# A change to a kernel

A Trainium2 kernel in raw Bass. Each change is traced through the code before it is run; then its result is given, and at the end why.

## The inputs

From the reference program:

~~~python
kernel_name = 'mk_adj_ffn_d1_adj_r2_e188a3'
~~~

The reference program's inputs, by name, type and shape:

~~~text
x: float32 [3327, 128]
adj: float32 [3327, 3327]
L0_gnn_gat_W: float32 [3, 128, 128]
L0_gnn_gat_a: float32 [3, 256, 1]
L0_gnn_edge_Wih: float32 [384, 128]
L0_gnn_edge_Whh: float32 [384, 128]
L0_gnn_edge_bih: float32 [384]
L0_gnn_edge_bhh: float32 [384]
L0_gnn_node_Wih: float32 [384, 128]
L0_gnn_node_Whh: float32 [384, 128]
L0_gnn_node_bih: float32 [384]
L0_gnn_node_bhh: float32 [384]
L0_ffn_gamma: float32 [128]
L0_ffn_beta: float32 [128]
L0_ffn_Wr: float32 [128, 8]
L0_ffn_br: float32 [8]
L0_ffn_W1: float32 [8, 128, 256]
L0_ffn_b1: float32 [8, 256]
L0_ffn_W2: float32 [8, 256, 128]
L0_ffn_b2: float32 [8, 128]
~~~

## The kernel

This version passes the check below. Parts that the changes do not touch are left out, as marked.

~~~python
from contextlib import ExitStack
import concourse.bass as bass
from concourse import mybir
import numpy as np
N = 3327
H = 128
HEADS = 3
TILES = -(-N // 128)
NP = TILES * 128
CHUNK = 512
CHUNKS = [(c, min(CHUNK, NP - c)) for c in range(0, NP, CHUNK)]
PARTS = ((0, 12), (12, TILES))
THIRDS = ((0, 8), (8, 16), (16, TILES))
SLOT = 8
ROWS = 3
SLOTS = 4
ALPHA = 0.2
NEG_INF = -9e15
LOWEST = -3e38
EPS = 1e-5
E = 8
HID = 256
HALVES = HID // 128
BLOCK = 416
BLOCKS = NP // BLOCK
SCORES = 2 * HEADS
STAT = 3
UW = 32
HE = H + SCORES + HEADS
GROWS = STAT * E
FREE = 2
def host_constants():
    ident = np.eye(128, dtype=np.float32)
# ... lines 34 to 44 left out
    iota = np.tile(np.arange(-E, 0, dtype=np.float32), (128, 1))
    return ident, sum_parts, pick_score, pick_expert, iota
class InOrder:
    def __init__(self, engine, semaphore):
        self.engine, self.semaphore, self.value = engine, semaphore, 0
    def done(self, instruction):
        instruction.then_inc(self.semaphore, 1)
        self.value = self.value + 1
        self.engine.wait_ge(self.semaphore, self.value)
GRU = {
# ... lines 55 to 59 left out
START = 10
def signalled(who, g, steps, back=0):
    each = GRU[who] if who == "settled" else len(GRU[who])
    return g * each + (START + steps - back * each)
def apart(engine, waits):
    engine.sem_inc(waits, 1)
def tiles_by_four(engine, first, end, body):
    rounds = (end - first) // SLOTS
    with engine.Fori(0, rounds) as p:
        for k in range(SLOTS):
            body(SLOTS * p + (first + k), k)
    for t in range(first + rounds * SLOTS, end):
        body(t, t % SLOTS)
class Steps:
    def __init__(self, engine, who, g, own=None):
        self.engine, self.who, self.g, self.own = engine, who, g, own
        self.signals, self.chain = [], 0
    def after(self, semaphore, who, name, back=0):
        self.engine.wait_ge(semaphore, signalled(who, self.g, GRU[who].index(name) + 1, back))
    def step(self, instruction, semaphore, name):
        self.signals.append(name)
        instruction.then_inc(semaphore, 1)
    def settled(self, instruction):
        self.chain += 1
        instruction.then_inc(self.own, 1)
        self.engine.wait_ge(self.own, signalled("settled", self.g, self.chain))
    def end(self):
        assert self.signals == GRU[self.who], self.signals
        assert self.own is None or self.chain == GRU["settled"], self.chain
def graph_layer_kernel(nc, x, x_t, adj_rows, adj_cols, diag, ident_in, sum_parts_in, pick_score_in,
# ... lines 90 to 93 left out
    ALU = mybir.AluOpType
    ACT = mybir.ActivationFunctionType
    AX = mybir.AxisListType
    ctx = ExitStack()
    with ctx:
        def sb(name, shape, dt=f32):
            return ctx.enter_context(nc.sbuf_tensor(name, shape, dt))
        def sem(name):
            return ctx.enter_context(nc.semaphore(name))
        psum = ctx.enter_context(nc.psum_tensor("psum", [128, 8 * 512], f32))
        bank = [psum[:, b * 512:(b + 1) * 512] for b in range(8)]
# ... lines 105 to 111 left out
        h_tile = sb("h_tile", [128, 2, HE])
        u_tile = sb("u_tile", [128, SLOTS, 2 * UW], bf16)
        node_w = sb("node_w", [128, 2, 3 * H])
        u_parts = sb("u_parts", [128, TILES, 2 * UW], bf16)
        ident = sb("ident", [128, 128])
# ... lines 117 to 136 left out
        NU = TILES * SCORES
# ... lines 138 to 145 left out
        masks = work[:, 0:SLOTS * CHUNK].bitcast(bf16).rearrange("p (b m c) -> p b m c", b=SLOTS, m=2)
# ... lines 147 to 150 left out
        RING = 2 * SLOT + 2
# ... lines 152 to 156 left out
        def carve(buffer, widths):
            views, at = [], 0
            for width in widths:
                views.append(buffer[:, at:at + width])
                at += width
            assert at <= buffer.shape[-1], (at, buffer.shape)
            return views
        (x_feat, xn, w1_f, w2_f) = carve(
            big[:, 0:RING * CHUNK + 2 * HEADS * CHUNK], [NP, NP, E * HID, E * HID])
# ... lines 166 to 175 left out
        (gw_f, bias_in_f, bias_f, gamma_sb, beta_sb, wr_sb, br_bc, b1_f, b2_sb, iota) = carve(
            u_parts[:, :, :].rearrange("p t c -> p (t c)").bitcast(f32),
            [HEADS * H, 12, 6, 1, 1, E, E, E * HALVES, H, E])
# ... lines 179 to 183 left out
        x_nm = heads[:, 2, :].rearrange("p (t f) -> p t f", f=H)
        RW = TILES * E
        (logit, rest, hot1, hot2, spare_f, gate, gbf_f, gparts_f, small_f) = (
            v for v in carve(work[:, 0:4096], [RW] * 6 + [RW // 2, STAT * RW, 6 * TILES]))
        logit, rest, hot1, hot2, picked, gate = (
            v.rearrange("p (t e) -> p t e", e=E) for v in (logit, rest, hot1, hot2, spare_f, gate))
        gbf = gbf_f.bitcast(bf16).rearrange("p (t e) -> p t e", e=E)
        gparts = gparts_f.rearrange("p (t q e) -> p t q e", q=STAT, e=E)
        first, second, where, gap, w_first, w_second = (small_f[:, k * TILES:(k + 1) * TILES] for k in range(6))
        act_f = work[:, 4096:4096 + 4 * BLOCK]
        act_h = act_f.rearrange("p (b a n) -> p b a n", b=2, a=HALVES)
        prod_h = heads[:, 0, 0:4 * BLOCK].rearrange("p (b a n) -> p b a n", b=2, a=HALVES)
        y_sb = heads[:, 1, 0:2 * BLOCK].rearrange("p (b n) -> p b n", b=2)
        x_in, small_in, gatw_in, consts = sem("x_in"), sem("small_in"), sem("gatw_in"), sem("consts")
        dve_order, pool_order = sem("dve_order"), sem("pool_order")
        h_ready, ht_psum, ht_ready = sem("h_ready"), sem("ht_psum"), sem("ht_ready")
        var_ready, root_ready = sem("var_ready"), sem("root_ready")
        v_psum, v_ready, u_clear, u_psum, u_ready = (sem(n) for n in (
            "v_psum", "v_ready", "u_clear", "u_psum", "u_ready"))
        a_in = [sem("a_in0"), sem("a_in1")]
        a_clear, a_tile, a_mask, a_used, a_sums, a_kept = (sem(f"a_{n}") for n in (
            "clear", "tile", "mask", "used", "sums", "kept"))
        s_psum, s_scaled, s_ready, s_stored = sem("s_psum"), sem("s_scaled"), sem("s_ready"), sem("s_stored")
        b_psum, b_ready, c_psum, c_ready, f_ready = (sem("b_psum"), sem("b_ready"), sem("c_psum"),
                                                     sem("c_ready"), sem("f_ready"))
        PATHS = ("plain", "signed")
        r_in = [sem(f"r_in{i}") for i in range(ROWS)]
        r_in_signed, r_free_signed = sem("r_in_signed"), sem("r_free_signed")
        r_max, r_exp, r_order = ({v: sem(f"{n}_{v}") for v in PATHS} for n in ("r_max", "r_exp", "r_order"))
        q_ready = sem("q_ready")
        h_in = [sem(f"h_in{i}") for i in range(3)]
        h_clear, h_copied, h_used, h_sums, h_kept = (sem(f"h_{n}") for n in (
            "clear", "copied", "used", "sums", "kept"))
        rows_done = sem("rows_done")
        k_ready, k_psum, k_rows, k_stored = (sem(f"k_{n}") for n in ("ready", "psum", "rows", "stored"))
        k_in = [sem("k_in0"), sem("k_in1")]
        d_stored, d_in = sem("d_stored"), sem("d_in")
        g_in = [sem(f"g_in{i}") for i in range(3)]
        g_y, g_e, g_w, g_mm, g_sums, g_kept = (sem("g_y"), sem("g_e"), sem("g_w"), sem("g_mm"),
                                               sem("g_sums"), sem("g_kept"))
        g_clear, g_relu, g_order_dve, g_tile = (sem(f"g_{n}") for n in ("clear", "relu", "order_dve", "tile"))
        early_in, pick_in, late_in, t_ready = sem("early_in"), sem("pick_in"), sem("late_in"), sem("t_ready")
        dense_in = sem("dense_in")
        by_pe, by_act, by_dve, dense_order = sem("by_pe"), sem("by_act"), sem("by_dve"), sem("dense_order")
        n_turned, n_normed, n_back, n_input = (sem(f"n_{n}") for n in ("turned", "normed", "back", "input"))
        l_psum, l_gap, l_weights, l_parts, l_turned, l_gates, l_rows = (
            sem(f"l_{n}") for n in ("psum", "gap", "weights", "parts", "turned", "gates", "rows"))
        m_hid, m_gate, m_act, m_prod, m_used, m_y, m_out = (
            sem(f"m_{n}") for n in ("hid", "gate", "act", "prod", "used", "y", "out"))
        m_stored = [sem("m_stored0"), sem("m_stored1")]
        dve_waits, pool_waits = sem("dve_waits"), sem("pool_waits")
        NCH = len(CHUNKS)
        EARLY_LOADS = 16
        parities = range(2)
        GROUPS = [(q, range(4 * q, min(4 * q + 4, TILES))) for q in range(-(-TILES // 4))]
        def stretches(c):
            for third, (t0, t1) in enumerate(THIRDS):
                yield t0, t0 + SLOT, (3 * c + third) % 2 * SLOT
            yield THIRDS[2][0] + SLOT, TILES, 2 * SLOT
        block = ctx.enter_context(nc.Block())
        @block.sync
        def _(sp):
# ... lines 246 to 250 left out
            for i in range(HEADS):
                sp.dma_start(att_vec[:, i, :], gat_a[i].rearrange("(s p) o -> p (s o)", p=128),
                             allow_slow_non_contiguous=True).then_inc(gatw_in, 16)
            for c, (c0, w) in enumerate(CHUNKS):
                for part, (t0, t1) in enumerate(PARTS):
                    if c > 0:
                        sp.wait_ge(a_used, TILES * (c - 1) + t1 + SLOTS)
                    src = adj_cols[t0 * 128:t1 * 128, c0:c0 + w].rearrange("(t p) c -> p t c", p=128)
                    sp.dma_start(cols[:, t0:t1, 0:w], src).then_inc(a_in[part], 16)
            def load_third(c, third, to, used, credit, loaded):
                c0, w = CHUNKS[c]
                t0, t1 = THIRDS[third]
                n = 3 * c + third
                if n >= 2:
                    sp.wait_ge(used, TILES * ((n - 2) // 3) + THIRDS[(n - 2) % 3][1] + credit)
                for a, b, at in ((t0, t0 + SLOT, n % 2 * SLOT), (t0 + SLOT, t1, 2 * SLOT)):
                    if a < b:
                        sp.dma_start(to[:, at:at + b - a, 0:w], adj_cols[a * 128:b * 128, c0:c0 + w]
                                     .rearrange("(t p) c -> p t c", p=128)).then_inc(loaded[third], 16)
            sp.wait_ge(a_used, TILES * NCH + SLOTS)
            for t in range(2):
                sp.dma_start(row[t], adj_rows[t * 128:(t + 1) * 128, :]).then_inc(r_in[t], 16)
# ... lines 273 to 313 left out
            for dst, src in early:
                sp.dma_start(dst, src, allow_slow_non_contiguous=True).then_inc(early_in, 16)
            sp.wait_ge(rows_done, 1)
            sp.dma_start(wih_e, edge_wih_t).then_inc(early_in, 16)
            sp.dma_start(whh_e, edge_whh_t).then_inc(early_in, 16)
            def to_all(k, i0, out, first, end):
                return sp.dma_start(out[:, :, first:end],
                                    stats_dram[i0:i0 + HEADS, first:end].partition_broadcast(128)).then_inc(k, 16)
# ... lines 322 to 324 left out
            for c, (c0, w) in enumerate(CHUNKS):
                for third, (t0, t1) in enumerate(THIRDS):
# ... lines 327 to 338 left out
                    load_third(c, third, ring, g_w, SLOTS, g_in)
            sp.wait_ge(g_w, TILES * NCH + SLOTS)
            for dst, src in ((x_feat, x_t), (diag_bc, diag.partition_broadcast(128))):
                sp.dma_start(dst, src).then_inc(late_in, 16)
            sp.wait_ge(g_mm, TILES * NCH + FREE)
            sp.dma_start(pick32[0:32, :, :], pick_expert_in).then_inc(pick_in, 16)
            sp.dma_start(w1_sb, w1.rearrange("e d f -> d e f")).then_inc(dense_in, 16)
            sp.dma_start(w2_sb, w2.rearrange("e (a p) d -> p e a d", p=128)).then_inc(dense_in, 16)
            with sp.Fori(0, BLOCKS // 2) as g:
                for b in parities:
                    sp.wait_ge(m_out, 2 * g + b + 1 + FREE)
                    sp.dma_start(out_t[:, bass.ds((2 * g + b) * BLOCK, BLOCK)], y_sb[:, b, :])\
                        .then_inc(m_stored[b], 16)
# ... lines 352 to 354 left out
        def _(pool):
# ... lines 356 to 358 left out
            nc.gpsimd.affine_select(out=off_diag[:, :], in_=off_diag[:, :], compare_op=ALU.not_equal,
                                    fill=0.0, base=0, pattern=[[-1, 128]], channel_multiplier=1)\
                .then_inc(consts, 1)
            def clear_diagonal(c, t, tile):
                c0, w = CHUNKS[c]
                if c0 <= t * 128 < c0 + w:
                    crossed = tile[:, t * 128 - c0:t * 128 - c0 + 128]
                    order.done(nc.gpsimd.affine_select(
                        out=crossed, in_=crossed, compare_op=ALU.not_equal, fill=0.0, base=0,
                        pattern=[[-1, 128]], channel_multiplier=1))
            pool.wait_ge(u_ready, 1)
            for c, (c0, w) in enumerate(CHUNKS):
                for part, (t0, t1) in enumerate(PARTS):
                    pool.wait_ge(a_in[part], 16 * (c + 1))
                    for t in range(t0, t1):
                        clear_diagonal(c, t, cols[:, t, :])
                    nc.gpsimd.nop().then_inc(a_clear, 1)
                    def copy_vectors(t, k):
                        n = TILES * c
                        pool.wait_ge(a_used, t + (n + 1))
                        nc.gpsimd.tensor_copy(u_tile[:, (n + k) % SLOTS, :],
                                              u_parts[:, bass.ds(t, 1), :].squeeze(1)).then_inc(a_tile, 1)
                    tiles_by_four(pool, t0, t1, copy_vectors)
            def feed(to, loaded, cleared, used, copied):
                for c in range(NCH):
                    for third, (t0, t1) in enumerate(THIRDS):
                        at = (3 * c + third) % 2 * SLOT
                        pool.wait_ge(loaded[third], (32 if third == 2 else 16) * (c + 1))
                        for t in range(t0, t1):
                            clear_diagonal(c, t, to[:, at + t - t0 if t < t0 + SLOT else SLOT + t - t0, :])
                        nc.gpsimd.nop().then_inc(cleared, 1)
                        with pool.Fori(0, (t1 - t0) // 2) as p:
                            for b in parities:
                                t = 2 * p + (t0 + b)
                                pool.wait_ge(used, TILES * c + 1 + t)
                                nc.gpsimd.tensor_copy(h_tile[:, b, 0:H], h[:, bass.ds(t, 1), 0:H].squeeze(1))\
                                    .then_inc(copied, 1)
            pool.wait_ge(h_ready, len(GROUPS))
            feed(ring_h, h_in, h_clear, h_used, h_copied)
            pool.wait_ge(h_used, TILES * NCH + FREE)
            feed(ring, g_in, g_clear, g_mm, g_tile)
        @block.scalar
        def _(act):
            def root(k):
                act.wait_ge(var_ready, k + 1)
                nc.scalar.activation(stats[:, 1, :], stats[:, 0, :], ACT.Sqrt).then_inc(root_ready, 1)
            root(0)
            for q in range(-(-TILES // 4)):
                n = min(4, TILES - 4 * q) * 128
                act.wait_ge(ht_psum, q + 1)
                nc.scalar.activation(h_t[:, q * 512:q * 512 + n], bank[q % 2][:, 0:n], ACT.Copy)\
                    .then_inc(ht_ready, 1)
            for c in range(NCH + 1):
                if c < NCH:
                    c0, w = CHUNKS[c]
                    act.wait_ge(a_sums, c + 1)
                    nc.scalar.activation(score_parts[:, c0:c0 + w], bank[c % 2][0:32, 0:w], ACT.Copy)\
                        .then_inc(a_kept, 1)
                    act.wait_ge(s_psum, c + 1)
                    if c >= 2:
                        act.wait_ge(s_ready, c - 1)
                    nc.scalar.activation(scaled[:, c % 2, 0:w], bank[2 + c % 2][0:32, 0:w], ACT.Copy,
                                         scale=ALPHA).then_inc(s_scaled, 1)
                if c >= 1:
                    c0, w = CHUNKS[c - 1]
                    for i in range(HEADS):
                        q = HEADS * (c - 1) + i
                        act.wait_ge(b_psum, q + 1)
# ... lines 427 to 430 left out
            def denominators_plain():
                nc.scalar.nop().then_inc(r_exp["plain"], HEADS + 1)
                with act.Fori(0, TILES // 2) as p:
                    for b in parities:
# ... lines 435 to 443 left out
            def denominators_signed():
                nc.scalar.nop().then_inc(r_exp["signed"], FREE)
                for head in range(HEADS):
                    with act.Fori(0, TILES // 2) as p:
                        for b in parities:
                            act.wait_ge(r_max["signed"], 2 * p + (TILES * head + b + 1))
                            nc.scalar.activation(masked[b], masked[b], ACT.Exp,
                                                 bias=neg_max[:, head, bass.ds(2 * p + b, 1)],
                                                 accum_out=denom[:, head, bass.ds(2 * p + b, 1)])\
                                .then_inc(r_exp["signed"], 1)
                act.wait_ge(r_exp["signed"], HEADS * TILES + FREE)
            with act.If(signed > 0):
                denominators_signed()
            with act.Else():
                denominators_plain()
            nc.scalar.nop().then_inc(rows_done, 1)
            act.wait_ge(k_psum, 1)
            nc.scalar.activation(by_row[:, 0, :], bank[7][0:HEADS * TILES, 0:128], ACT.Copy, scale=-1.0)\
# ... lines 462 to 468 left out
            LAST = HEADS - 1
            def exponentials(v):
                for c, (c0, w) in enumerate(CHUNKS):
                    if v == "signed":
                        with act.Fori(0, TILES) as t:
                            act.wait_ge(g_y, t + (TILES * c + 1))
                            place = wexp[:, 0:2, :, 0:w].rearrange("p b i c -> p (b i) c")
                            nc.scalar.activation(place, place, ACT.Exp, scale=-1.0).then_inc(g_e, 1)
                        continue
                    def tile(t, k):
                        n = TILES * c
                        slot = (n + k) % SLOTS
                        place = wexp[:, slot, LAST, 0:w]
                        act.wait_ge(g_w, t + (n + 1))
                        nc.scalar.activation(place, rowbuf[:, LAST, c0:c0 + w], ACT.Relu,
                                             bias=h[:, bass.ds(t, 1), H + SCORES + LAST]).then_inc(g_relu, 1)
                        act.wait_ge(g_y, t + (n + 1))
                        both = wexp[:, slot, 0:LAST, 0:w]
                        nc.scalar.activation(both, both, ACT.Exp, scale=-1.0)
                        act.wait_ge(g_relu, t + (n + 1))
                        nc.scalar.activation(place, place, ACT.Exp, scale=-1.0).then_inc(g_e, 1)
                    if c < 2:
                        act.wait_ge(k_in[c], 16)
# ... lines 492 to 543 left out
        def _(dve):
# ... lines 545 to 562 left out
                def inverse_root():
                    nc.vector.tensor_scalar(value, variance, EPS, None, ALU.add).then_inc(var_ready, 1)
                    roots.append(1)
                    dve.wait_ge(root_ready, len(roots))
                    order.done(nc.vector.reciprocal(inv, inv))
                    order.done(nc.vector.tensor_tensor(spare, inv, inv, ALU.mult))
                    order.done(nc.vector.tensor_tensor(spare, spare, value, ALU.mult))
                    order.done(nc.vector.tensor_scalar(spare, spare, -0.5, 1.5, ALU.mult, ALU.add))
                    order.done(nc.vector.tensor_tensor(inv, inv, spare, ALU.mult))
# ... lines 572 to 605 left out
                    def make_masks(t, k):
                        n = TILES * c
                        place = (n + k) % SLOTS
                        dve.wait_ge(a_used, t + (n + 1))
                        tile = cols[:, bass.ds(t, 1), 0:w].squeeze(1)
                        nc.vector.tensor_scalar(masks[:, place, 0, 0:w], tile, 0.0, None, ALU.is_gt)
                        nc.vector.tensor_scalar(masks[:, place, 1, 0:w], tile, 0.0, None, ALU.is_lt)\
                            .then_inc(a_mask, 1)
# ... lines 614 to 632 left out
            def maxima_plain():
                step = r_order["plain"]
                nc.vector.nop().then_inc(r_max["plain"], ROWS * HEADS)
                EACH = 6
                def clear_row(p, j):
                    b, turn = j % ROWS, j // ROWS
                    dve.wait_ge(r_in[b], 32 * p + 16 * (turn + 1))
                    crossed = row[b][:, bass.ds((EACH * p + j) * 128, 128)]
                    nc.vector.tensor_tensor(crossed, crossed, off_diag[:, :], ALU.mult).then_inc(step, 1)
                def mask_row(p, j):
                    b = j % ROWS
                    dve.wait_ge(step, 2 * EACH * p + (2 * j + 1))
                    nc.vector.tensor_scalar(row[b], row[b], 0.0, -NEG_INF, ALU.is_le, ALU.mult).then_inc(step, 1)
                def take(p, j, last=False):
                    ahead = (p, j + 1) if j < EACH - 1 else (p + 1, 0)
                    dve.wait_ge(step, 2 * EACH * p + (2 * j + 2))
# ... lines 649 to 667 left out
            def maxima_signed():
                step = r_order["signed"]
                nc.vector.nop().then_inc(r_free_signed, 1)
                EACH = 7
                for head in range(HEADS):
# ... lines 673 to 705 left out
                                                    row_max[:, 2:3], -1.0, None, ALU.mult)\
                                .then_inc(r_max["signed"], 1)
            with dve.If(signed > 0):
                maxima_signed()
                dve.wait_ge(r_max["signed"], HEADS * TILES)
            with dve.Else():
                maxima_plain()
            dve.wait_ge(rows_done, 1)
            order.done(nc.vector.tensor_scalar(inv_denom[:, :, :], denom[:, :, :], float(HEADS), None, ALU.mult))
            nc.vector.reciprocal(inv_denom[:, :, :], inv_denom[:, :, :]).then_inc(k_ready, 1)
            def keep(c):
                c0, w = CHUNKS[c]
                dve.wait_ge(g_sums, c + 1)
                if c == 0:
                    dve.wait_ge(d_in, 16)
                for i in range(HEADS):
                    nc.vector.tensor_tensor(heads[:, i, c0:c0 + w], heads[:, i, c0:c0 + w],
                                            bank[3 * (c % 2) + i][:, 0:w], ALU.mult).then_inc(g_kept, 1)
            def products_signed():
                nc.vector.nop().then_inc(g_w, SLOTS)
                for c, (c0, w) in enumerate(CHUNKS):
                    if c < 2:
                        dve.wait_ge(k_in[c], 16)
                    for first, end, at in stretches(c):
                        dve.wait_ge(g_clear, 3 * c + min(first // SLOT, 2) + 1)
                        with dve.Fori(0, end - first) as p:
                            n, t = TILES * c + first, p + first
                            for s in parities:
                                for i in range(HEADS):
                                    last = nc.vector.tensor_scalar(
                                        wexp[:, s, i, 0:w], rowbuf[:, i, c0:c0 + w],
                                        h[:, bass.ds(t, 1), H + HEADS * s + i], 0.0, ALU.subtract, ALU.max)
                            last.then_inc(g_y, 1)
                            dve.wait_ge(g_e, p + (n + 1))
                            dve.wait_ge(g_mm, p + (n + 2))
                            for s, part in enumerate((ALU.max, ALU.min)):
                                for i in range(HEADS):
# ... lines 743 to 747 left out
                            nc.vector.tensor_tensor(wadj[:, 0, :, 0:w], wadj[:, 0, :, 0:w],
                                                    wadj[:, 1, :, 0:w], ALU.add).then_inc(g_w, 1)
                    keep(c)
            def products_plain():
                nc.vector.nop().then_inc(g_w, SLOTS)
                def distance(c, t, k):
                    c0, w = CHUNKS[c]
                    n = TILES * c
                    dve.wait_ge(g_w, t + (n + 1))
                    for i in range(HEADS - 1):
                        last = nc.vector.tensor_scalar(wexp[:, (n + k) % SLOTS, i, 0:w], rowbuf[:, i, c0:c0 + w],
                                                       h[:, bass.ds(t, 1), H + i], 0.0, ALU.subtract, ALU.max)
                    last.then_inc(g_y, 1)
                def product(c, t, k, place):
                    c0, w = CHUNKS[c]
                    n = TILES * c
                    dve.wait_ge(g_e, t + (n + 1))
                    dve.wait_ge(g_mm, t + (n + 1))
                    nc.vector.tensor_tensor(wadj[:, k % 2, :, 0:w], wexp[:, (n + k) % SLOTS, :, 0:w],
                                            ring[:, bass.ds(place, 1), 0:w].broadcast_to([128, HEADS, w]),
                                            ALU.mult).then_inc(g_w, 1)
                dve.wait_ge(k_in[0], 16)
                distance(0, 0, 0)
                for c in range(NCH):
                    for first, end, at in stretches(c):
                        dve.wait_ge(g_clear, 3 * c + min(first // SLOT, 2) + 1)
                        if end - first < SLOTS:
                            for t in range(first, end):
# ... lines 776 to 793 left out
            for c in range(2):
                nc.vector.tensor_tensor(bias[:, c, :], bias_in[:, 2 * c, :], bias_in[:, 2 * c + 1, :], ALU.add)\
                    .then_inc(t_ready, 1)
            nc.vector.nop().then_inc(by_dve, START)
            nc.vector.nop().then_inc(dense_order, START)
            with dve.Fori(0, BLOCKS // 2) as gg:
                for b in parities:
# ... lines 801 to 803 left out
                    def candidate(gru, reset, bank_in, bank_hn, name):
                        at.settled(nc.vector.scalar_tensor_tensor(
                            out=reset, in0=bank_hn[:, 0:BLOCK], scalar=bias_in[:, 2 * gru + 1, 2:3], in1=reset,
                            op0=ALU.add, op1=ALU.mult))
                        at.step(nc.vector.scalar_tensor_tensor(
                            out=reset, in0=bank_in[:, 0:BLOCK], scalar=bias_in[:, 2 * gru, 2:3], in1=reset,
                            op0=ALU.add, op1=ALU.add), by_dve, name + " candidate")
                    def mix(out, update, cand, name):
                        at.after(by_act, "act", name + " tanh")
                        at.settled(nc.vector.tensor_tensor(out, h_t[:, here], cand, ALU.subtract))
                        at.settled(nc.vector.tensor_tensor(out, out, update, ALU.mult))
                        at.settled(nc.vector.tensor_tensor(out, out, cand, ALU.add))
# ... lines 816 to 832 left out
            def spread_out(value):
                return value.unsqueeze(2).broadcast_to(wide)
            def largest(values, best, hot):
                order.done(nc.vector.tensor_reduce(best, values, AX.X, ALU.max))
                order.done(nc.vector.tensor_tensor(picked, values, spread_out(best), ALU.is_equal))
                order.done(nc.vector.tensor_tensor(picked, picked, codes, ALU.mult))
                order.done(nc.vector.tensor_reduce(where, picked, AX.X, ALU.min))
                order.done(nc.vector.tensor_tensor(hot, codes, spread_out(where), ALU.is_equal))
# ... lines 841 to 846 left out
            largest(rest, second, hot2)
            nc.vector.tensor_tensor(gap, first, second, ALU.subtract).then_inc(l_gap, 1)
            dve.wait_ge(l_weights, 1)
            nc.vector.tensor_tensor(hot1, hot1, spread_out(w_first), ALU.mult)
            order.done(nc.vector.tensor_tensor(hot2, hot2, spread_out(w_second), ALU.mult))
            order.done(nc.vector.tensor_tensor(gate, hot1, hot2, ALU.add))
            for q in range(STAT):
                order.done(nc.vector.tensor_copy(gbf, gate))
                order.done(nc.vector.tensor_copy(gparts[:, :, q, :], gbf))
                if q < STAT - 1:
                    order.done(nc.vector.tensor_tensor(gate, gate, gparts[:, :, q, :], ALU.subtract))
            nc.vector.nop().then_inc(l_parts, 1)
            for q, tiles in GROUPS:
                w = len(tiles) * 128
                dve.wait_ge(l_gates, q + 1)
                nc.vector.tensor_copy(gates_t[0:GROWS, q * 512:q * 512 + w],
                                      gates_bf[0:GROWS, q * 512:q * 512 + w]).then_inc(l_rows, 1)
            nc.vector.nop().then_inc(m_prod, FREE)
            nc.vector.nop().then_inc(m_out, FREE)
            for b in parities:
                nc.vector.nop().then_inc(m_stored[b], 16)
            with dve.Fori(0, BLOCKS // 2) as gg:
                for gb in parities:
                    for e in range(E):
                        b, n = e % 2, E * gb + e
                        dve.wait_ge(m_act, 2 * E * gg + (n + 1))
                        dve.wait_ge(m_gate, 2 * E * gg + (n + 1))
                        dve.wait_ge(m_used, 2 * E * gg + (n + 1))
                        nc.vector.tensor_tensor(
                            prod_h[:, b, :, :], act_h[:, b, :, :],
                            bank[4 + b][:, 0:BLOCK].unsqueeze(1).broadcast_to([128, HALVES, BLOCK]), ALU.mult)\
                            .then_inc(m_prod, 1)
                    dve.wait_ge(m_y, 2 * gg + (gb + 1))
                    dve.wait_ge(m_stored[gb], 16 * gg + 16)
                    nc.vector.tensor_tensor(y_sb[:, gb, :], bank[6 + gb][:, 0:BLOCK],
                                            x_feat[:, bass.ds((2 * gg + gb) * BLOCK, BLOCK)], ALU.add)\
                        .then_inc(m_out, 1)
        @block.tensor
        def _(pe):
            pe.wait_ge(small_in, 48)
            pe.wait_ge(consts, 2)
            pe.wait_ge(gatw_in, 16 * (1 + HEADS))
            for i in range(HEADS):
                last = nc.tensor.matmul(bank[2][:, 2 * i:2 * i + 2], gat_wt_sb[:, i, :], att_vec[:, i, :],
                                        start=True, stop=True)
# ... lines 892 to 908 left out
            last.then_inc(u_psum, 1)
            def clear(out, free=None):
                m = out.shape[0]
                return nc.tensor.matmul(out, zero_bf[:, 0:m], zero_bf[:, 0:out.shape[1]], start=True, stop=False)
            def close(out):
                m = out.shape[0]
                return nc.tensor.matmul(out, zero_bf[:, 0:m], zero_bf[:, 0:out.shape[1]], start=False, stop=True)
            pe.wait_ge(u_ready, 1)
            for c in range(NCH + 2):
                if 1 <= c <= NCH:
                    c0, w = CHUNKS[c - 1]
                    pe.wait_ge(a_kept, c)
                    if c >= 3:
                        pe.wait_ge(s_ready, c - 2)
                    nc.tensor.matmul(bank[2 + (c - 1) % 2][0:32, 0:w], sum_parts[:, :],
                                     score_parts[:, c0:c0 + w], start=True, stop=True).then_inc(s_psum, 1)
                if c >= 2:
                    c0, w = CHUNKS[c - 2]
                    pe.wait_ge(s_ready, c - 1)
                    for i in range(HEADS):
                        q = HEADS * (c - 2) + i
                        if q >= 2:
                            pe.wait_ge(b_ready, q - 1)
                        nc.tensor.matmul(bank[4 + q % 2][:, 0:w], pick_score[:, i, :], scores[:, c0:c0 + w],
                                         start=True, stop=True).then_inc(b_psum, 1)
                    for t in range(c0 // 128, (c0 + w) // 128):
                        last = nc.tensor.matmul(bank[6][:, t * SCORES:(t + 1) * SCORES],
                                                scores[:, t * 128:(t + 1) * 128], ident[0:32, 0:SCORES],
                                                start=True, stop=True)
                    last.then_inc(c_psum, 1)
                if c < NCH:
                    w = CHUNKS[c][1]
                    parts = bank[c % 2][0:32, 0:w]
                    last = clear(parts)
                    if c == 0:
                        last.then_inc(a_used, SLOTS)
                    def add_up(t, k):
                        n = TILES * c
                        place = (n + k) % SLOTS
                        pe.wait_ge(a_tile, t + (n + 1))
                        pe.wait_ge(a_mask, t + (n + 1))
                        nc.tensor.matmul(parts, u_tile[:, place, 0:UW], masks[:, place, 0, 0:w], start=False,
                                         stop=False)
                        nc.tensor.matmul(parts, u_tile[:, place, UW:2 * UW], masks[:, place, 1, 0:w], start=False,
                                         stop=False).then_inc(a_used, 1)
                    tiles_by_four(pe, 0, TILES, add_up)
                    close(parts).then_inc(a_sums, 1)
            pe.wait_ge(f_ready, 1)
            signed = pe.value_load(flag[0:1, 0:1])
            pe.wait_ge(c_ready, 1)
            pe.wait_ge(b_ready, HEADS * NCH)
            for c, (c0, w) in enumerate(CHUNKS):
                last = clear(bank[c][:, 0:w])
                if c == 0:
                    last.then_inc(h_used, FREE)
                for first, end, at in stretches(c):
                    with pe.Fori(0, (end - first) // 2) as p:
                        for b in parities:
                            pe.wait_ge(h_copied, 2 * p + (TILES * c + first + b + 1))
                            nc.tensor.matmul(bank[c][:, 0:w], h_tile[:, b, 0:H],
                                             ring_h[:, bass.ds(2 * p + (at + b), 1), 0:w].squeeze(1), start=False,
                                             stop=False).then_inc(h_used, 1)
                last = close(bank[c][:, 0:w])
            last.then_inc(h_sums, 1)
            pe.wait_ge(rows_done, 1)
            nc.tensor.transpose(bank[7][0:HEADS * TILES, 0:128], neg_max[:, :, :].rearrange("p i t -> p (i t)"),
                                ident[:, :]).then_inc(k_psum, 1)
            pe.wait_ge(h_kept, NCH)
            pe.wait_ge(k_ready, 1)
            nc.tensor.transpose(bank[7][0:HEADS * TILES, 128:256], inv_denom[:, :, :].rearrange("p i t -> p (i t)"),
                                ident[:, :]).then_inc(k_psum, 1)
            def sum_heads(v):
                for c, (c0, w) in enumerate(CHUNKS):
                    if c >= 2:
                        pe.wait_ge(g_kept, HEADS * (c - 1))
                    sums = [bank[3 * (c % 2) + i][:, 0:w] for i in range(HEADS)]
                    for out in sums:
                        last = clear(out)
                    if c == 0:
                        last.then_inc(g_mm, FREE)
                    with pe.Fori(0, TILES // 2) as p:
                        for b in parities:
                            pe.wait_ge(g_tile, 2 * p + (TILES * c + b + 1))
                            pe.wait_ge(g_w, 2 * p + (TILES * c + b + 1 + SLOTS))
                            for i in range(HEADS):
                                last = nc.tensor.matmul(sums[i], h_tile[:, b, 0:H],
                                                        wadj[:, b if v == "plain" else 0, i, 0:w],
                                                        start=False, stop=False)
                            last.then_inc(g_mm, 1)
                    for out in sums:
                        last = close(out)
                    last.then_inc(g_sums, 1)
            with pe.If(signed > 0):
                sum_heads("signed")
            with pe.Else():
                sum_heads("plain")
            nc.tensor.nop().then_inc(by_pe, START)
            pe.wait_ge(g_kept, HEADS * NCH)
            pe.wait_ge(early_in, 16 * (EARLY_LOADS + 2))
            with pe.Fori(0, BLOCKS // 2) as gg:
                for b in parities:
                    here = bass.ds((2 * gg + b) * BLOCK, BLOCK)
                    at = Steps(pe, "pe", 2 * gg + b)
                    attention = gru_tmp[:, b, 0, :]
                    def both(out, gru, a, inp):
                        wih, whh = gru_w[gru]
                        nc.tensor.matmul(out[:, 0:BLOCK], wih[:, a * H:(a + 1) * H], inp, start=True, stop=False)
                        return nc.tensor.matmul(out[:, 0:BLOCK], whh[:, a * H:(a + 1) * H], h_t[:, here],
                                                start=False, stop=True)
                    def single(out, w, inp):
                        return nc.tensor.matmul(out[:, 0:BLOCK], w[:, 2 * H:3 * H], inp, start=True, stop=True)
# ... lines 1020 to 1031 left out
                    at.after(by_act, "act", "node gates", back=1)
                    at.after(by_act, "act", "attention")
                    both(bank[5], 1, 0, attention)
                    both(bank[6], 1, 1, attention)
                    at.step(single(bank[7], wih_n, attention), by_pe, "node")
                    at.end()
            pe.wait_ge(by_dve, signalled("dve", BLOCKS, 0))
            for q, tiles in GROUPS:
                for t in tiles:
                    last = nc.tensor.transpose(bank[q][:, (t - tiles[0]) * 128:(t - tiles[0] + 1) * 128],
                                               x_feat[:, t * 128:(t + 1) * 128], ident[:, :])
                last.then_inc(n_turned, 1)
            for q, tiles in GROUPS:
                pe.wait_ge(n_normed, q + 1)
                for t in tiles:
                    last = nc.tensor.transpose(bank[q][:, (t - tiles[0]) * 128:(t - tiles[0] + 1) * 128],
                                               x_nm[:, t, :], ident[:, :])
                last.then_inc(n_back, 1)
            for q, tiles in GROUPS:
                pe.wait_ge(n_input, q + 1)
                for t in tiles:
                    last = nc.tensor.matmul(bank[7][:, t * E:(t + 1) * E], xn[:, t * 128:(t + 1) * 128], wr_sb,
                                            start=True, stop=True)
            last.then_inc(l_psum, 1)
            pe.wait_ge(l_parts, 1)
            for q, tiles in GROUPS:
                for t in tiles:
                    last = nc.tensor.transpose(bank[q][0:GROWS, (t - tiles[0]) * 128:(t - tiles[0] + 1) * 128],
                                               gparts[:, t].rearrange("p q e -> p (q e)"), ident[:, :])
                last.then_inc(l_turned, 1)
            pe.wait_ge(l_rows, len(GROUPS))
            pe.wait_ge(dense_in, 32)
            nc.tensor.nop().then_inc(m_used, FREE)
            with pe.Fori(0, BLOCKS // 2) as gg:
                for gb in parities:
                    here = bass.ds((2 * gg + gb) * BLOCK, BLOCK)
                    y = bank[6 + gb][:, 0:BLOCK]
                    pe.wait_ge(m_out, 2 * gg + (gb + 1))
                    nc.tensor.matmul(y, b2_sb[0:GROWS, :], gates_t[0:GROWS, here], start=True, stop=False)
                    def down(e):
                        pe.wait_ge(m_prod, 2 * E * gg + (E * gb + e + 1 + FREE))
                        for a in range(HALVES):
                            last = nc.tensor.matmul(y, w2_sb[:, e, a, :], prod_h[:, e % 2, a, :], start=False,
                                                    stop=False)
                        last.then_inc(m_used, 1)
                        return last
                    for e in range(E):
                        b, n = e % 2, E * gb + e
                        pe.wait_ge(m_prod, 2 * E * gg + (n + 1))
                        for a in range(HALVES):
                            last = nc.tensor.matmul(bank[2 * b + a][:, 0:BLOCK],
                                                    w1_sb[:, e, a * 128:(a + 1) * 128], xn[:, here],
                                                    start=True, stop=True)
                        last.then_inc(m_hid, 1)
                        nc.tensor.matmul(bank[4 + b][:, 0:BLOCK], pick_bf[0:GROWS, e, :], gates_bf[0:GROWS, here],
                                         start=True, stop=True).then_inc(m_gate, 1)
                        if e >= 1:
                            down(e - 1)
                    down(E - 1)
                    close(y).then_inc(m_y, 1)
def kernel(**inputs):
    import concourse.bacc as bacc
    from concourse.bass_utils import run_bass_kernel_spmd
    def arr(name):
        return np.ascontiguousarray(inputs[name])
    x, adj = arr("x"), arr("adj")
    x_pad = np.zeros((NP, H), x.dtype)
    x_pad[:N] = x
    rows = np.zeros((NP, NP), adj.dtype)
    rows[:N, :N] = adj
    ident, sum_parts, pick_score, pick_expert, iota = host_constants()
    data = [("x", x_pad), ("x_t", x_pad.T), ("adj_rows", rows), ("adj_cols", rows.T), ("diag", rows.diagonal()),
            ("ident", ident), ("sum_parts", sum_parts), ("pick_score", pick_score),
            ("pick_expert", pick_expert), ("iota", iota), ("gat_w", arr("L0_gnn_gat_W")),
            ("gat_w_t", arr("L0_gnn_gat_W").transpose(0, 2, 1)), ("gat_a", arr("L0_gnn_gat_a")),
            ("edge_wih_t", arr("L0_gnn_edge_Wih").T), ("edge_whh_t", arr("L0_gnn_edge_Whh").T),
            ("edge_bih", arr("L0_gnn_edge_bih")), ("edge_bhh", arr("L0_gnn_edge_bhh")),
            ("node_wih_t", arr("L0_gnn_node_Wih").T), ("node_whh_t", arr("L0_gnn_node_Whh").T),
            ("node_bih", arr("L0_gnn_node_bih")), ("node_bhh", arr("L0_gnn_node_bhh")),
            ("gamma", arr("L0_ffn_gamma")), ("beta", arr("L0_ffn_beta")), ("wr", arr("L0_ffn_Wr")),
            ("br", arr("L0_ffn_br")), ("w1", arr("L0_ffn_W1")), ("b1", arr("L0_ffn_b1")),
            ("w2", arr("L0_ffn_W2")), ("b2", arr("L0_ffn_b2"))]
    nc = bacc.Bacc("TRN2", target_bir_lowering=False, num_devices=1)
    arrays, args = {}, []
    for name, a in data:
        a = np.ascontiguousarray(a)
        arrays[f"{name}_dram"] = a
        args.append(nc.dram_tensor(f"{name}_dram", a.shape, mybir.dt.from_np(a.dtype),
                                   kind="ExternalInput").ap())
    out = nc.dram_tensor("out_dram", (H, NP), mybir.dt.float32, kind="ExternalOutput").ap()
    scratch = [nc.dram_tensor(name, (SCORES, NP), mybir.dt.float32, kind="Internal").ap()
               for name in ("scores_dram", "stats_dram")]
    graph_layer_kernel(nc, *args, out, *scratch)
    result = run_bass_kernel_spmd(nc, [arrays], core_ids=[0])
    return np.ascontiguousarray(result.results[0]["out_dram"][:, :N].T)
~~~

## The check

Each version is built for the chip and then run in the instruction-level simulator with its race detector on. The run must end, and the outputs must be finite and agree with the reference within bounds. A version can fail by a data race, a semaphore race, a deadlock, NaN or inf, wrong values, a read of memory that it has not written, or a refusal by the build. The simulator fills memory that was never written with NaN and refuses most reads of bytes that still belong to an earlier tile. The race detector takes semaphore waits and drains, with what follows from them, as order. Queue order serves between TensorE's matmuls and transposes, except in the row-tile case below; on another engine it does not order a compute instruction's write after an earlier compute instruction's read, whatever the distance. It also counts as data races, when nothing orders them, two engines on one PSUM bank and 32-partition quadrant, reads included; two matmuls from different row tiles of one tiling mode into one bank and quadrant; and two Pool instructions in which different Q7 cores both read or both write the same 16 partitions, the cores being counted from each operand's start partition. A wait on an engine's compute instruction covers its earlier compute instructions. Most reads of SBUF or PSUM bytes last written under another tensor's name are refused, padding included.

## Change 1, to the kernel above

~~~diff
--- before.py
+++ after.py
@@ -939,20 +939,24 @@
                 if c < NCH:
                     w = CHUNKS[c][1]
                     parts = bank[c % 2][0:32, 0:w]
-                    last = clear(parts)
                     if c == 0:
-                        last.then_inc(a_used, SLOTS)
-                    def add_up(t, k):
+                        nc.tensor.nop().then_inc(a_used, SLOTS)
+                    def add_up(t, k, first=False, last=False):
                         n = TILES * c
                         place = (n + k) % SLOTS
                         pe.wait_ge(a_tile, t + (n + 1))
                         pe.wait_ge(a_mask, t + (n + 1))
-                        nc.tensor.matmul(parts, u_tile[:, place, 0:UW], masks[:, place, 0, 0:w], start=False,
+                        nc.tensor.matmul(parts, u_tile[:, place, 0:UW], masks[:, place, 0, 0:w], start=first,
                                          stop=False)
-                        nc.tensor.matmul(parts, u_tile[:, place, UW:2 * UW], masks[:, place, 1, 0:w], start=False,
-                                         stop=False).then_inc(a_used, 1)
-                    tiles_by_four(pe, 0, TILES, add_up)
-                    close(parts).then_inc(a_sums, 1)
+                        done = nc.tensor.matmul(parts, u_tile[:, place, UW:2 * UW], masks[:, place, 1, 0:w],
+                                                start=False, stop=last)
+                        done.then_inc(a_used, 1)
+                        return done
+                    for t in range(SLOTS):
+                        add_up(t, t, first=t == 0)
+                    tiles_by_four(pe, SLOTS, TILES - 1, add_up)
+                    add_up(TILES - 1, (TILES - 1) % SLOTS, last=True)
+                    nc.tensor.nop().then_inc(a_sums, 1)
             pe.wait_ge(f_ready, 1)
             signed = pe.value_load(flag[0:1, 0:1])
             pe.wait_ge(c_ready, 1)
@@ -982,22 +986,22 @@
                     if c >= 2:
                         pe.wait_ge(g_kept, HEADS * (c - 1))
                     sums = [bank[3 * (c % 2) + i][:, 0:w] for i in range(HEADS)]
-                    for out in sums:
-                        last = clear(out)
                     if c == 0:
-                        last.then_inc(g_mm, FREE)
-                    with pe.Fori(0, TILES // 2) as p:
+                        nc.tensor.nop().then_inc(g_mm, FREE)
+                    def add_pair(p, first=False, last=False):
                         for b in parities:
                             pe.wait_ge(g_tile, 2 * p + (TILES * c + b + 1))
                             pe.wait_ge(g_w, 2 * p + (TILES * c + b + 1 + SLOTS))
                             for i in range(HEADS):
-                                last = nc.tensor.matmul(sums[i], h_tile[:, b, 0:H],
+                                done = nc.tensor.matmul(sums[i], h_tile[:, b, 0:H],
                                                         wadj[:, b if v == "plain" else 0, i, 0:w],
-                                                        start=False, stop=False)
-                            last.then_inc(g_mm, 1)
-                    for out in sums:
-                        last = close(out)
-                    last.then_inc(g_sums, 1)
+                                                        start=first and b == 0, stop=last and b == 1)
+                            done.then_inc(g_mm, 1)
+                    add_pair(0, first=True)
+                    with pe.Fori(1, TILES // 2 - 1) as p:
+                        add_pair(p)
+                    add_pair(TILES // 2 - 1, last=True)
+                    nc.tensor.nop().then_inc(g_sums, 1)
             with pe.If(signed > 0):
                 sum_heads("signed")
             with pe.Else():
@@ -1041,17 +1045,19 @@
                     last = nc.tensor.transpose(bank[q][:, (t - tiles[0]) * 128:(t - tiles[0] + 1) * 128],
                                                x_feat[:, t * 128:(t + 1) * 128], ident[:, :])
                 last.then_inc(n_turned, 1)
-            for q, tiles in GROUPS:
-                pe.wait_ge(n_normed, q + 1)
-                for t in tiles:
-                    last = nc.tensor.transpose(bank[q][:, (t - tiles[0]) * 128:(t - tiles[0] + 1) * 128],
-                                               x_nm[:, t, :], ident[:, :])
-                last.then_inc(n_back, 1)
-            for q, tiles in GROUPS:
-                pe.wait_ge(n_input, q + 1)
-                for t in tiles:
-                    last = nc.tensor.matmul(bank[7][:, t * E:(t + 1) * E], xn[:, t * 128:(t + 1) * 128], wr_sb,
-                                            start=True, stop=True)
+            for q in range(len(GROUPS) + 1):
+                if q < len(GROUPS):
+                    tiles = GROUPS[q][1]
+                    pe.wait_ge(n_normed, q + 1)
+                    for t in tiles:
+                        last = nc.tensor.transpose(bank[q][:, (t - tiles[0]) * 128:(t - tiles[0] + 1) * 128],
+                                                   x_nm[:, t, :], ident[:, :])
+                    last.then_inc(n_back, 1)
+                if q >= 1:
+                    pe.wait_ge(n_input, q)
+                    for t in GROUPS[q - 1][1]:
+                        last = nc.tensor.matmul(bank[7][:, t * E:(t + 1) * E], xn[:, t * 128:(t + 1) * 128], wr_sb,
+                                                start=True, stop=True)
             last.then_inc(l_psum, 1)
             pe.wait_ge(l_parts, 1)
             for q, tiles in GROUPS:
@@ -1072,9 +1078,8 @@
                         pe.wait_ge(m_prod, 2 * E * gg + (E * gb + e + 1 + FREE))
                         for a in range(HALVES):
                             last = nc.tensor.matmul(y, w2_sb[:, e, a, :], prod_h[:, e % 2, a, :], start=False,
-                                                    stop=False)
+                                                    stop=e == E - 1 and a == HALVES - 1)
                         last.then_inc(m_used, 1)
-                        return last
                     for e in range(E):
                         b, n = e % 2, E * gb + e
                         pe.wait_ge(m_prod, 2 * E * gg + (n + 1))
@@ -1088,7 +1093,7 @@
                         if e >= 1:
                             down(e - 1)
                     down(E - 1)
-                    close(y).then_inc(m_y, 1)
+                    nc.tensor.nop().then_inc(m_y, 1)
 def kernel(**inputs):
     import concourse.bacc as bacc
     from concourse.bass_utils import run_bass_kernel_spmd
~~~

### Trace

1. Hunks in order.
   - Score sums (`add_up`): `clear(parts)` and `close(parts)` go. `start=first` and `stop=last` move to real matmuls on `bank[c % 2][0:32, 0:w]`. `a_used` gets SLOTS from a PE `nop`, and `a_sums` gets its increment from another.
   - `sum_heads`: the same on banks `3 * (c % 2) + i`. The first and last pairs are peeled, and `g_mm` FREE and `g_sums` come from `nop`s.
   - Normalisation: the transposes to `bank[q]` (`n_normed`, `n_back`) and the router matmuls to `bank[7]` (`n_input`, `l_psum`) are interleaved with a lag of one group.
   - `down`: `stop` is set on the last matmul, and its return value goes.
   - End of a feed-forward block: `close(y).then_inc(m_y, 1)` becomes `nc.tensor.nop().then_inc(m_y, 1)`.

2. Do the `add_up` trips cover every tile once? TILES = 26, NP = 3328, NCH = 7, and the last chunk is 256 wide. The Python loop gives t = 0..3 with k = t. `tiles_by_four(pe, 4, 25, add_up)` has rounds = 21 // 4 = 5, so the Fori body takes t = 4p + 4 + k: 4..7 first, 12..15 at p = 2, 20..23 last. The tail is t = 24 with k = 0. The final call is t = 25 with k = 1. With c = 1, n = 26: t = 25 uses slot (26 + 1) % 4 = 3, and Pool's `copy_vectors` and DVE's `make_masks` index slots by the same formula. Each tile raises `a_used` once, so chunk 0 ends at 4 + 26 = 30, which is what SP's `TILES * (c - 1) + t1 + SLOTS` expects at c = 1, t1 = 26. Counts agree.

3. Does accumulation begin correctly without the zero matmul? The first matmul at t = 0 has `start=True` and writes all of `[0:32, 0:w]`. By the Trainium skill's PSUM page, the first flag clears the bits of the bank on the written quadrant and overwrites. The second matmul of t = 0 then adds. Both cover the same 32 rows and w columns, so no column is missed.
   Reuse of a bank: chunk 2 starts bank 0 after `pe.wait_ge(a_kept, c)` with c = 2, so ACT has copied chunks 0 and 1. Closed by that wait.

4. Can the credit `nop` for `a_used` deadlock or free something early? Pool waits for `a_used` ≥ t + 1, and the `nop` gives 4 without waiting for `a_tile`. Tiles 0..3 proceed, and tile 4 needs 5, so the t = 0 matmul. At c = 0 no earlier matmul reads `u_tile` or `masks` in the printed lines, and PE has already passed `pe.wait_ge(u_ready, 1)`. No cycle.

5. Is the end of the score group signalled? The writer is:
   `done = nc.tensor.matmul(parts, u_tile[:, place, UW:2 * UW], ...)` with `done.then_inc(a_used, 1)`,
   followed by `nc.tensor.nop().then_inc(a_sums, 1)`.
   The reader is `act.wait_ge(a_sums, c + 1)` and then the Copy from `bank[c % 2][0:32, 0:w]`.
   For c = 0, tile 25's matmul brings `a_used` to 30. PE has no wait on that value before the `nop`. Before the change, `close(parts)` was itself a matmul into the bank, so its increment came on completion after everything earlier.
   The Trainium skill's PSUM page shows exactly the pattern matmul, nop with increment, read by another engine, and calls it unsafe: a nop is handled by the sequencer, which waits only until earlier instructions are dispatched. So `a_sums` may reach 1 while the t = 25 matmul still writes bank 0, quadrant 0.

6. Does another wait of ACT cover that matmul? Before the Copy at c = 0, ACT has waited on `ht_psum` and `var_ready`, both earlier phases. It has no wait on `a_used`. The waits `s_psum` and `s_ready` come after the Copy. At c = 1, `s_psum` 1 covers chunk 0's matmuls, being raised by a later matmul, but not chunk 1's. Nothing printed orders the last matmul before the Copy.
   Could the check's clause that a wait on an engine's compute instruction covers its earlier compute instructions include a `nop`? Printed uses elsewhere put a completion wait in front where a `nop` announces data: `order.done(...)` before `nc.gpsimd.nop().then_inc(a_clear, 1)`, `order.done` before the `l_parts` nop, and `act.wait_ge(r_exp["signed"], HEADS * TILES + FREE)` before `rows_done`. That fits a sequencer-only `nop`, though it does not settle how the detector models it.

7. `sum_heads`: pairs 0, then Fori p = 1..11, then 12, so tiles 0..25 once each. `start` falls on b = 0 of pair 0 for three different banks, and `stop` on b = 1 of pair 12. `g_mm` ends chunk 0 at 2 + 26 = 28, and the `g_tile` and `g_w` thresholds are unchanged. Bank reuse at c = 2 waits for `g_kept` ≥ 3.
   The end is `nc.tensor.nop().then_inc(g_sums, 1)`, and DVE's `keep` waits only for `g_sums` and, at c = 0, `d_in`. In `products_signed` the last `g_mm` wait for p + n + 2 with t = 25, n = 0 is 27, which covers tile 24; tile 25's matmuls reach 28. The tail of `products_plain` is partly left out. `keep` thus reads banks whose last matmuls only the `nop` announces, as in step 5.

8. Interleaved normalisation: at q = 0 only transposes; at q = 1 PE waits for `n_normed` 2, transposes into bank 1, then waits for `n_input` 1 and writes `bank[7]` columns 0..31. At q = 7 only group 6's two tiles remain, columns 192..207. Transposes use banks 0..6, so bank 7 stays separate. A cycle would need the unseen normalise code to hold `n_input` 1 until a later `n_back`; those lines are left out, so no finding is made. `l_psum` sits on a real matmul.

9. Feed-forward: `start=True` is on the `b2_sb` matmul, and `stop` on e = 7, a = 1. That last matmul raises `m_used`; `nc.tensor.nop().then_inc(m_y, 1)` follows at once. DVE waits for `m_y` ≥ 1, then reads `bank[6 + gb][:, 0:BLOCK]`. Its latest `m_used` wait in block 0 is n + 1 = 8 with FREE = 2 credited, so it covers `down(5)` only. `down(6)` and `down(7)` are unguarded apart from the `nop`. The same fault a third time.

10. Weighing: trip counts, slots, start flags and bank reuse hold. Three group ends (`a_sums`, `g_sums`, `m_y`) are announced by a PE `nop` right behind the matmul that is still to land. The first met is ACT's Copy of `bank[0]` against tile 25's matmul, on one bank and quadrant. It stands on every schedule because no wait orders the pair. The forecast is a data race there; the doubt is whether the detector lets a `nop` cover earlier matmuls.

Verdict before the run: it fails with a data race (chance of passing: 24 in 100).

### Result

The version failed with a data race.

~~~text
PsumBankConflict: PSUM bank conflict (core 0): Activation READ(psum) and the earlier PE WRITE(psum) both use PSUM bank 0, partitions 0-31, and nothing orders them: the earlier instruction is PE instruction #107 and engine Activation is only synchronized with PE instructions through #99.
Prior Instruction I-11313 :  PE Matmult out=[dt.float32@psum_set:[[4096, 32], [1, 512]]] in=[dt.bfloat16@work_set+1536:[[12288, 128], [1, 512]], dt.bfloat16@u_tile_set+96:[[256, 128], [1, 32]]] start_tensor_calc=False stop_tensor_calc=True tile_size=(128, 32) tile_position=(0, 0)  update:S[a_used]++1
Current Instruction I-2858 : ACT Activation wait:S[a_sums]>=1 out=[dt.float32@heads_set:[[9984, 32], [1, 512]]] in=[dt.float32@psum_set:[[4096, 32], [1, 512]], 0, 1, 0] func=ActivationFunctionType.Copy  update:S[a_kept]++1
~~~

## Trying a fix

Step 5 found this fault. The prior write, PE instruction #107, is tile 25's matmul with `update:S[a_used]++1`; ACT's `wait:S[a_sums]>=1` synchronises only through #99. Steps 7 and 9 name the same slip at `g_sums` and `m_y`; all three are mended.

~~~diff
--- before.py
+++ after.py
@@ -957,4 +957,5 @@
                     tiles_by_four(pe, SLOTS, TILES - 1, add_up)
                     add_up(TILES - 1, (TILES - 1) % SLOTS, last=True)
+                    pe.wait_ge(a_used, TILES * (c + 1) + SLOTS)
                     nc.tensor.nop().then_inc(a_sums, 1)
             pe.wait_ge(f_ready, 1)
@@ -1002,4 +1003,5 @@
                         add_pair(p)
                     add_pair(TILES // 2 - 1, last=True)
+                    pe.wait_ge(g_mm, TILES * (c + 1) + FREE)
                     nc.tensor.nop().then_inc(g_sums, 1)
             with pe.If(signed > 0):
@@ -1094,4 +1096,5 @@
                             down(e - 1)
                     down(E - 1)
+                    pe.wait_ge(m_used, 2 * E * gg + (E * (gb + 1) + FREE))
                     nc.tensor.nop().then_inc(m_y, 1)
 def kernel(**inputs):
~~~

PE now waits for its last real matmul before each announcing `nop`. The thresholds are exact: chunk 0 gives 26 + 4 = 30 for `a_used` and 26 + 2 = 28 for `g_mm`; block 0 gives 8 + 2 = 10 for `m_used`. Those increments come from PE matmuls already issued, so no cycle arises. The remaining risk is the interleaved normalisation, whose partner lines are left out, and later code that the first race hid. Chance of passing: 86 in 100.

The patched version passed the check.

The run confirms that the patched version ends without a race on this check, and the interleaved normalisation passes with it; it was not run on a chip. The patch cures the fault, though the waits at `g_sums` and `m_y` were not tested alone. "Those increments come from PE matmuls" is too wide: 4, 2 and 2 of them are `nop` credits. PE gives up issuing later matmuls while the group's last one lands; ACT and DVE could instead wait for those counts themselves.

## Why change 1 failed

The deciding rule is on the Trainium skill's PSUM page: a nop runs on the sequencer, which waits only until earlier instructions are dispatched, so its increment does not signal completion. Before the change `close(parts)`, itself a matmul, carried the increment. A chip could be harmed too: the page calls the pattern unsafe, and a collision raises `PSUM_COLLISION` and gives colliding readers mostly wrong data.

The trace in hindsight. The forecast before the first run was right. Step 5 decided it, with step 6 ruling out any other ACT wait. Step 7 slips in "with t = 25, n = 0 is 27": in `products_signed` n is `TILES * c + first` = 24 and p = 1, and 1 + 24 + 2 = 27, so its conclusion holds. The doubt left in steps 6 and 10, whether a `nop` covers earlier matmuls for the checker, is settled: with neither a wait that covers them nor an explicit drain before it, it does not. The ends at `g_sums` and `m_y`, named in steps 7 and 9, were never run unguarded past the first race. Step 7's plain branch and step 8's normalise order rested on left-out lines; the patched version keeps the interleaving of step 8 as it was and passes.

To carry over. When a change removes a closing matmul that carried a group's completion increment, check that what announces the group rests on the completion of the last real matmul, and not on a trailing TensorE `nop` with neither a wait for that matmul nor an explicit drain before it, which signals dispatch and not completion.
